# A change to a kernel

A Trainium2 kernel in raw Bass. Each change is traced through the code before it is run; then its result is given, and at the end why.

## The inputs

From the reference program:

~~~python
kernel_name = 'mk_xattn_ffn_d1_seqx_r4_be12e7'
~~~

The reference program's inputs, by name, type and shape:

~~~text
x: float32 [128, 128, 256]
ctx_768: float32 [128, 128, 192]
mask_BxS2_bf1: bool [128, 128]
L0_xattn_Wq: float32 [256, 256]
L0_xattn_Wk: float32 [192, 256]
L0_xattn_Wv: float32 [192, 256]
L0_xattn_Wo: float32 [256, 256]
L0_ffn_Wg: float32 [256, 16]
L0_ffn_bg: float32 [16]
L0_ffn_W1: float32 [16, 256, 1024]
L0_ffn_b1: float32 [16, 1024]
L0_ffn_W2: float32 [16, 1024, 256]
L0_ffn_b2: float32 [16, 256]
~~~

## The kernel

This version passes the check below. Parts that the changes do not touch are left out, as marked.

~~~python
from contextlib import ExitStack
import concourse.bass as bass
from concourse import mybir
F32 = mybir.dt.float32
F32R = mybir.dt.float32r
BF16 = mybir.dt.bfloat16
I32 = mybir.dt.int32
U8 = mybir.dt.uint8
ALU = mybir.AluOpType
ACT = mybir.ActivationFunctionType
AX_X = mybir.AxisListType.X
P = 128
B, S, D = 128, 128, 256
C = 192
CK = C // 2
H, HD = 16, 16
E, HID, CAP = 16, 1024, 1024
G = 4
NG = B // G
T = G * S
NT = B * S
DC = D // P
# ... lines 23 to 28 left out
VW = HD + 1
ROW = D + 4
MC = HID // P
NH = 2 * E
HS = CAP // 2
class Step:
    def __init__(self, c, j=None):
        self.c, self.j = c, j
    def has(self, d, n=NG):
        return self.j is not None or 0 <= self.c + d < n
    def n(self, per, d, k=0):
        const = per * (self.c + d) + k
        return const if self.j is None else self.j * (2 * per) + const
    def half(self, per, d, k=0):
        const = per * ((self.c + d) // 2) + k
        return const if self.j is None else self.j * per + const
    def par(self, d):
        return (self.c + d) % 2
def wait_apart(eng, sem, value):
    eng.wait_ge(sem, value)
    if not isinstance(value, int):
        eng.nop(nofuse=True)
def matmul_split(nc, out, a, b, first, last):
    nc.tensor.matmul(out, a[0], b[0], start=first, stop=False)
    nc.tensor.matmul(out, a[1], b[0], start=False, stop=False)
    return nc.tensor.matmul(out, a[0], b[1], start=False, stop=last)
class Chain:
    def __init__(self, eng, sem, per_loop=0):
        self.eng, self.sem, self.n, self.per_loop, self.j = eng, sem, 0, per_loop, None
    def mark(self, ins):
        ins.then_inc(self.sem, 1)
        self.n += 1
        return self.n
    def wait(self, n, apart=False):
        value = n if self.j is None else self.j * self.per_loop + n
        if apart:
            wait_apart(self.eng, self.sem, value)
        else:
            self.eng.wait_ge(self.sem, value)
    def link(self, ins, apart=False):
        self.wait(self.mark(ins), apart)
# ... lines 70 to 74 left out
def steps(eng, do, chain=None, first=-3, loop=(1, 13), last=NG):
# ... lines 76 to 87 left out
def attention_phase(nc, io, dr, sem):
    with ExitStack() as ctx:
        def sb(name, shape, dt=F32):
            return ctx.enter_context(nc.sbuf_tensor(name, shape, dt))
        def ps(name, shape, dt=F32):
            return ctx.enter_context(nc.psum_tensor(name, shape, dt))
        ident = sb("ident", [P, P])
        before = sb("before", [P, P], BF16)
        ones = sb("ones", [P, P], BF16)
        onesf = sb("onesf", [P, P])
# ... lines 98 to 107 stand in the diff
        exp_scale = sb("exp_scale", [P, B])
        group_scale = [sb(f"group_scale{i}", [P, G]) for i in range(2)]
        empty_row = sb("empty_row", [P, ROW])
# ... lines 111 to 118 stand in the diff
        Ks = [sb(f"Ks{i}", [P, H, T], BF16) for i in range(2)]
        V = [sb(f"V{i}", [P, G, H * VW + 16]) for i in range(2)]
        M = sb("M", [P, G, H])
        Mparts = sb("Mparts", [H, 2, T], BF16)
# ... lines 123 to 129 stand in the diff
        x2T = sb("x2T", [P, DC, T])
        st1 = sb("st1", [P, G, 6])
        ag1 = sb("ag1", [P, G, 2])
# ... lines 133 to 137 left out
        lg = sb("lg", [P, G, E])
        lmax = sb("lmax", [P, G])
        hit = sb("hit", [P, G, E])
        best = sb("best", [P, G])
# ... lines 142 to 153 left out
        psA = [ps(f"psA{i}", [P, T]) for i in range(2)]
        psS1 = [ps(f"psS1{i}", [P, G, S]) for i in range(2)]
        psS2 = [ps(f"psS2{i}", [P, G, S]) for i in range(2)]
        psAV = ps("psAV", [P, G, S])
        psO = ps("psO", [P, T])
        def flat(bank):
            return bank[:].rearrange("p g s -> p (g s)")
# ... lines 161 to 167 stand in the diff
        out_sb = io["out"].rearrange("b s d -> s b d")
        weights_loaded = sem("weights_loaded")
# ... lines 170 to 175 left out
        dve_const = sem("dve_const")
# ... lines 177 to 187 left out
        mT_done, v_done, xT_done, cT_done, qk_done, x2T_done, lg_done, pos_done = (
# ... lines 189 to 200 stand in the diff
        low_ready, rstd1_ready, rstd2_ready = (sem(x) for x in ("low_ready", "rstd1_ready", "rstd2_ready"))
        block = ctx.enter_context(nc.Block())
        @block.sync
# ... lines 204 to 213 stand in the diff
            wait_apart(sp, empty_ready, 1)
            rows = dr["rows"].rearrange("(p r) n -> p r n", p=P)
            sp.dma_start(rows, empty_row[:].rearrange("p (r n) -> p r n", r=1).broadcast_to([P, NT // P, ROW])).then_inc(rows_emptied, 16)
# ... lines 217 to 271 left out
        def _(pool):
# ... lines 273 to 287 left out
            def step(st):
# ... lines 289 to 295 left out
                if st.has(2):
                    for i in range(2 * DC):
                        wait_apart(pool, middle_kept, st.n(2 * DC, 2, i + 1))
                        part, c = parts[i // DC], i % DC
# ... lines 300 to 316 left out
        @block.scalar
# ... lines 318 to 324 stand in the diff
                    act.wait_ge(parts_stored[st.par(1)], st.half(64, 1, 64))
                nc.scalar.copy(parts[i // DC][:, i % DC, 0, :], qk_bank[i]).then_inc(high_kept, 1)
# ... lines 327 to 367 stand in the diff
                        if c == 0 and st.has(-2):
                            act.wait_ge(lg_done, st.n(1, -1))
# ... lines 370 to 376 stand in the diff
                            act.wait_ge(s2_done, st.n(16, 0, 4 * t + k + 1))
                            if k == 0 and (t >= 2 or st.has(-1)):
                                act.wait_ge(av_done, st.n(G, 0, t - 1))
                            if t == 0 and k == 0:
                                act.wait_ge(scale_ready, st.n(1, 0, 1))
                            nc.scalar.activation(
                                PT[t % 2][:, 4 * k:4 * k + 4, :], psS2[k % 2][:], ACT.Exp,
# ... lines 384 to 390 stand in the diff
                            on_turned_back(st, 0, t - 2)
                    if t >= 1 and st.has(0):
                        act.wait_ge(av_done, st.n(G, 0, t))
                        nc.scalar.copy(OT[:], psAV[:]).then_inc(ot_kept, 1)
            steps(act, step)
        @block.vector
        def _(dve):
# ... lines 398 to 409 left out
            chain.link(nc.vector.tensor_copy(PT[0][:, 0, :], mask8))
            nc.vector.tensor_scalar(maskrow[:], PT[0][:, 0, :], 1.0, BIG, ALU.subtract, ALU.mult).then_inc(maskrow_ready, 1)
            chain.link(nc.vector.tensor_reduce(anyrow[:], PT[0][:, 0, :], AX_X, ALU.max))
# ... lines 413 to 423 stand in the diff
            nc.vector.tensor_copy(exp_scale[:], psS2[0][:, 0, :]).then_inc(any_spread, 1)
            dve.wait_ge(any_spread, 2)
            def invert(st, d, b):
                dve.wait_ge(o_turned, st.n(G, d, b + 1))
                return chain.mark(nc.vector.reciprocal(inv[:], psO[:].rearrange("p (h w) -> p h w", w=32)[:, :, HD]))
            def norm(st, d, b, inverted):
                chain.wait(inverted)
                nc.vector.tensor_tensor(On[:], psO[:].rearrange("p (h w) -> p h w", w=32)[:, :, 0:HD],
                                        inv[:].rearrange("p (h w) -> p h w", w=1).broadcast_to([P, H, HD]),
                                        ALU.mult).then_inc(norm_done, 1)
            def add_residual(st, d, b):
                p = st.par(d)
# ... lines 436 to 442 stand in the diff
            def maxima(st, t, k):
                if st.has(1) and t < G:
                    dve.wait_ge(s1_done, st.n(16, 1, 4 * t + k + 1))
                    if t == 0 and k == 0 and st.has(0):
                        dve.wait_ge(mT_done, st.n(1, 1))
                    nc.vector.tensor_reduce(M[:, t, 4 * k:4 * k + 4], psS1[k % 2][:], AX_X, ALU.max).then_inc(max_done, 1)
            def leave_rest(st, i):
                dve.wait_ge(high_kept, st.n(4, 2, i + 1))
                if i >= 2 or st.has(1):
# ... lines 452 to 457 stand in the diff
                return a[:].rearrange("p (g e) -> p g e", e=1).broadcast_to([P, G, E])
            def step(st):
                p1, p3 = st.par(-1), st.par(3)
                route = st.has(-1)
                if st.has(0):
                    if st.has(-2):
                        wait_apart(dve, exp_done, st.n(16, -1))
                    nc.vector.tensor_copy(group_scale[st.par(0)][:], exp_scale[:, bass.ds(st.n(G, 0), G)]).then_inc(scale_ready, 1)
# ... lines 466 to 485 stand in the diff
                        dve.wait_ge(x2T_done, st.n(2, -1))
                    for b in range(G):
# ... lines 488 to 594 stand in the diff
                        dve.wait_ge(xT_done, st.n(2, 3))
                    for b in range(G):
                        last = normalise(xn[:, b, :], x_in[p3][:, b, :], ag1[:, b, 0:1], rstd1[:, b:b + 1])
# ... lines 598 to 607 left out
        def _(pe):
            pe.wait_ge(any_ready, 1)
            nc.tensor.matmul(psS2[0][:, 0, :], onesf[:], PT[0][:, 1, :], start=True, stop=True).then_inc(any_spread, 1)
            pe.wait_ge(dve_const, 1)
# ... lines 612 to 644 stand in the diff
                    last = nc.tensor.transpose(bank[0:cols, b * P:(b + 1) * P], src[:, b, at:at + cols], ident[:])
                last.then_inc(done, 1)
# ... lines 647 to 652 stand in the diff
                        last = nc.tensor.transpose(psA[0][0:H, b * P:(b + 1) * P], M[:, b, :], ident[:])
                    last.then_inc(mT_done, 1)
                if st.has(-1):
                    turn_on(st, -1, G - 2)
                if st.has(1):
# ... lines 658 to 709 stand in the diff
# ... lines 710 to 720 left out
            def scores_by_key(st, t, k):
                if not st.has(0) or t == G:
                    return
                if t == 0 and k == 0:
                    pe.wait_ge(mrows_loaded[st.par(0)], st.half(32, 0, 32))
                if t == 0 and k < 2 and st.has(2):
                    pe.wait_ge(rest_ready, st.n(4, 2, 1 + 2 * k))
                elif t or k >= 2 or st.has(-1):
                    pe.wait_ge(exp_done, st.n(16, 0, 4 * t + k - 1))
                p, r = st.par(0), KROWS + 3
                for i in range(4):
                    h = 4 * k + i
                    last = nc.tensor.matmul(psS2[k % 2][:, i, :], Ks[p][0:r, h, t * S:(t + 1) * S],
                                            Qs[p][0:r, h, t * S:(t + 1) * S], start=True, stop=True)
                last.then_inc(s2_done, 1)
            def scores_by_query(st, t, k):
                if not st.has(1) or t == G:
# ... lines 738 to 747 stand in the diff
                    pe.wait_ge(max_done, st.n(16, 1, 4 * t + k - 1))
                p, r = st.par(1), KROWS + 1
                for i in range(4):
                    h = 4 * k + i
                    last = nc.tensor.matmul(psS1[k % 2][:, i, :], Qs[p][0:r, h, t * S:(t + 1) * S],
                                            Ks[p][0:r, h, t * S:(t + 1) * S], start=True, stop=True)
                last.then_inc(s1_done, 1)
            def weigh_values(st, t, k):
# ... lines 756 to 760 left out
                if k == 0 and (t >= 2 or st.has(-1)):
                    pe.wait_ge(ot_kept, st.n(G, 0, t - 1))
# ... lines 763 to 766 left out
                if k == 3:
# ... lines 768 to 778 stand in the diff
                        positions(st)
                    scores_by_key(st, t, 1)
# ... lines 781 to 784 left out
                    if result and t < G:
                        turn_on(st, 0, t - 2)
                    scores_by_query(st, t, 2)
# ... lines 788 to 795 stand in the diff
        def sb(name, shape, dt=F32):
            return ctx.enter_context(nc.sbuf_tensor(name, shape, dt))
        def ps(name, shape, dt=F32):
            return ctx.enter_context(nc.psum_tensor(name, shape, dt))
        NS = HS // P
        ident = sb("ident2", [P, P])
# ... lines 802 to 806 left out
        w1 = [[sb(f"w1_{n}{i}", [P, DC, HID], F32R) for n in ("high", "low")] for i in range(2)]
        w2 = [[sb(f"w2_{n}{i}", [P, MC, D], F32R) for n in ("high", "low")] for i in range(2)]
        b2 = [sb(f"b2_{i}", [P, D]) for i in range(2)]
        rows = [sb(f"rows{i}", [P, NS, ROW]) for i in range(2)]
        ids = [sb(f"ids{i}", [P, NS], I32) for i in range(2)]
        xe = sb("xe", [P, NS, D])
        xeT = [[sb(f"xeT_{n}{i}", [P, DC, HS], F32R) for n in ("high", "low")] for i in range(2)]
        hf = [sb(f"hf{i}", [P, HS]) for i in range(2)]
        h = [sb(f"h_{n}", [P, MC, HS], F32R) for n in ("high", "low")]
# ... lines 816 to 822 left out
        rows_loaded = [sem(f"rows_loaded{i}") for i in range(2)]
# ... lines 824 to 828 left out
        xe_ready, xeT_done, xeT_high_ready, xeT_ready, h_done, hf_kept, h_high_ready, h_ready = (
            sem(x) for x in ("xe_ready", "xeT_done", "xeT_high_ready", "xeT_ready", "h_done", "hf_kept",
                             "h_high_ready", "h_ready"))
# ... lines 832 to 834 left out
        class Half(Step):
            def n(self, per, d, k=0):
                const = per * (self.c + d) + k
                return const if self.j is None else self.j * (4 * per) + const
            def half(self, per, d, k=0):
                const = per * ((self.c + d) // 2) + k
                return const if self.j is None else self.j * (2 * per) + const
# ... lines 842 to 858 left out
        def _(sp):
# ... lines 860 to 882 left out
            for p in range(2):
                wait_apart(sp, scattered[p], 16 * NS * NH // 2)
        @block.gpsimd
        def _(pool):
            nc.gpsimd.memset(ident[:], 0.0).then_inc(ident_zero, 1)
            wait_apart(pool, ident_zero, 1)
# ... lines 889 to 903 stand in the diff
                    for s in range(NS):
# ... lines 905 to 950 left out
        def _(dve):
# ... lines 952 to 954 left out
            def low(part, whole, high):
                return nc.vector.tensor_tensor(part, whole, high.bitcast(F32), ALU.subtract)
# ... lines 957 to 968 left out
            def low_of_xe(st, d):
                p = st.par(d)
                for c in range(DC):
                    dve.wait_ge(xeT_high_ready, st.n(2, d, c + 1))
                    low(xeT[p][1][:, c, :], psT[c][:], xeT[p][0][:, c, :]).then_inc(xeT_ready, 1)
            for i in range(4):
                low_of_weights(Half(0), 0, i)
            def do(st):
                if st.has(1, NH):
                    p = st.par(1)
# ... lines 979 to 988 stand in the diff
                    p = st.par(0)
                    if st.has(-2, NH):
                        dve.wait_ge(scattered[p], st.half(16 * NS, 0))
# ... lines 992 to 1041 left out
def build(nc, io):
    dr = {
        "rows": nc.dram_tensor("rows_dram", [NT, ROW], F32, kind="Internal").ap(),
        "qparts": nc.dram_tensor("qparts_dram", [2, 3, D, T], BF16, kind="Internal").ap(),
        "kparts": nc.dram_tensor("kparts_dram", [2, 3, D, T], BF16, kind="Internal").ap(),
        "maskrow": nc.dram_tensor("maskrow_dram", [B, S], BF16, kind="Internal").ap(),
    }
    with ExitStack() as ctx:
        def sem(name):
            return ctx.enter_context(nc.semaphore(name))
# ... lines 1052 to 1059 left out
    arrays, io = {}, {}
# ... lines 1061 to 1065 left out
        io[name] = nc.dram_tensor(f"in_{name}", a.shape, _mybir.dt.from_np(a.dtype), kind="ExternalInput").ap()
    io["out"] = nc.dram_tensor("out_dram", (B, S, D), F32, kind="ExternalOutput").ap()
    build(nc, io)
    result = _run(nc, [arrays], core_ids=[0])
    return result.results[0]["out_dram"]
~~~

## The check

Each version is built for the chip and then run in the instruction-level simulator with its race detector on. The run must end, and the outputs must be finite and agree with the reference within bounds. A version can fail by a data race, a semaphore race, a deadlock, NaN or inf, wrong values, a read of memory that it has not written, or a refusal by the build. The simulator fills memory that was never written with NaN and refuses most reads of bytes that still belong to an earlier tile.

## Change 1, to the kernel above

~~~diff
--- before.py
+++ after.py
@@ -98,10 +98,10 @@
         half_neg = sb("half_neg", [P, G])
         first_e = sb("first_e", [P, E])
         gate_bias = sb("gate_bias", [P, E])
-        wq = sb("wq", [P, DC, D])
-        wk = sb("wk", [CK, 2, D])
-        wv = sb("wv", [CK, 2, D])
-        wo = sb("wo", [P, DC, D])
+        wq = [sb(f"wq_{n}", [P, DC, D], F32R) for n in ("high", "low")]
+        wk = [sb(f"wk_{n}", [CK, 2, D], F32R) for n in ("high", "low")]
+        wv = [sb(f"wv_{n}", [CK, 2, D], F32R) for n in ("high", "low")]
+        wo = [sb(f"wo_{n}", [P, DC, D], F32R) for n in ("high", "low")]
         wg = sb("wg", [P, DC, P])
         maskrow = sb("maskrow", [B, S], BF16)
         anyrow = sb("anyrow", [B, 1])
@@ -111,8 +111,8 @@
         x_in = [sb(f"x_in{i}", [P, G, D]) for i in range(2)]
         c_in = [sb(f"c_in{i}", [P, G, C]) for i in range(2)]
         xn = sb("xn", [P, G, D])
-        xT = sb("xT", [P, DC, T])
-        cT = [sb(f"cT{i}", [CK, 2, T]) for i in range(2)]
+        xT = [sb(f"xT_{n}", [P, DC, T], F32R) for n in ("high", "low")]
+        cT = [[sb(f"cT_{n}{i}", [CK, 2, T], F32R) for n in ("high", "low")] for i in range(2)]
         parts = [sb(f"parts{i}", [P, DC, 3, T], BF16) for i in range(2)]
         rest = [sb(f"rest{i}", [P, T]) for i in range(2)]
         Qs = [sb(f"Qs{i}", [P, H, T], BF16) for i in range(2)]
@@ -123,7 +123,7 @@
         PT = [sb(f"PT{i}", [P, H, S]) for i in range(2)]
         OT = sb("OT", [P, G, S])
         On = sb("On", [P, H, HD])
-        OnT = sb("OnT", [P, DC, S])
+        OnT = [sb(f"OnT_{n}", [P, DC, S], F32R) for n in ("high", "low")]
         inv = sb("inv", [P, H])
         xr = [sb(f"xr{i}", [P, G, ROW]) for i in range(2)]
         xn2 = sb("xn2", [P, G, D])
@@ -161,7 +161,8 @@
         v_bank = (psA[1][:], flat(psS1[0]))
         xT_bank = (flat(psS1[1]), flat(psS2[0]))
         cT_bank = (flat(psS2[1]), psA[0][:])
-        x2T_bank = (psA[1][:], flat(psS1[0]))
+        x2T_bank = (psA[1][:], psO[:])
+        result_bank = (psA[0], psA[0], psO, psO)
         qk_bank = (flat(psS2[0]), flat(psS1[1]), flat(psS2[1]), psA[0][:])
         x2d = io["x"].rearrange("b s d -> s b d")
         c2d = io["ctx_768"].rearrange("b s d -> s b d")
@@ -189,12 +190,13 @@
             sem(x) for x in ("mT_done", "v_done", "xT_done", "cT_done", "qk_done", "x2T_done", "lg_done", "pos_done"))
         s1_done, s2_done, av_done, o_turned, on_turned, wo_done = (
             sem(x) for x in ("s1_done", "s2_done", "av_done", "o_turned", "on_turned", "wo_done"))
-        v_kept, xT_kept, cT_kept, high_kept, middle_kept, x2T_kept, exp_done, ot_kept, onT_kept, expl_done = (
-            sem(x) for x in ("v_kept", "xT_kept", "cT_kept", "high_kept", "middle_kept", "x2T_kept", "exp_done", "ot_kept",
-                             "onT_kept", "expl_done"))
+        v_kept, high_kept, middle_kept, x2T_kept, exp_done, ot_kept, expl_done = (
+            sem(x) for x in ("v_kept", "high_kept", "middle_kept", "x2T_kept", "exp_done", "ot_kept", "expl_done"))
+        xT_high_kept, cT_high_kept, onT_high_kept = (sem(x) for x in ("xT_high_kept", "cT_high_kept", "onT_high_kept"))
         xn_ready, xn2_ready, stats1, rest_ready, max_done, mparts_ready, norm_done, x1_done, stats2, lg_kept, oh_ready, route_ready, pos_kept = (
             sem(x) for x in ("xn_ready", "xn2_ready", "stats1", "rest_ready", "max_done", "mparts_ready", "norm_done", "x1_done", "stats2",
                              "lg_kept", "oh_ready", "route_ready", "pos_kept"))
+        xT_ready, cT_ready, onT_ready = (sem(x) for x in ("xT_ready", "cT_ready", "onT_ready"))
         scale_ready = sem("scale_ready")
         dve_chain = sem("dve_chain")
         pool_chain = sem("pool_chain")
@@ -204,10 +206,9 @@
         def _(sp):
             sp.dma_start(x_in[0][:], x2d[:, 0:G, :]).then_inc(x_loaded[0], 16)
             sp.dma_start(c_in[0][:], c2d[:, 0:G, :]).then_inc(c_loaded[0], 16)
-            sp.dma_start(xT[:, :, 0:D], io["L0_xattn_Wq"].rearrange("(c p) n -> p c n", p=P)).then_inc(weights_loaded, 16)
-            sp.dma_start(cT[0][:, :, 0:D], io["L0_xattn_Wk"].rearrange("(c p) n -> p c n", p=CK)).then_inc(weights_loaded, 16)
-            sp.dma_start(wv[:], io["L0_xattn_Wv"].rearrange("(c p) n -> p c n", p=CK)).then_inc(weights_loaded, 16)
-            sp.dma_start(wo[:], io["L0_xattn_Wo"].rearrange("(c p) n -> p c n", p=P)).then_inc(weights_loaded, 16)
+            for staged, name, rows in ((xn[:, 0:2, :], "L0_xattn_Wq", P), (xn2[0:CK, 0:2, :], "L0_xattn_Wk", CK),
+                                       (xn[0:CK, 2:4, :], "L0_xattn_Wv", CK), (xn2[:, 2:4, :], "L0_xattn_Wo", P)):
+                sp.dma_start(staged, io[name].rearrange("(c p) n -> p c n", p=rows)).then_inc(weights_loaded, 16)
             sp.dma_start(gate_bias[:], io["L0_ffn_bg"].rearrange("(a n) -> a n", a=1).broadcast_to([P, E])).then_inc(weights_loaded, 16)
             sp.dma_start(lg[:, 0:DC, :], io["L0_ffn_Wg"].rearrange("(c p) n -> p c n", p=P)).then_inc(weights_loaded, 16)
             sp.dma_start(M[:, :, :].rearrange("p g h -> p (g h)").bitcast(U8)[:, 0:S], io["mask_BxS2_bf1"]).then_inc(mask_loaded, 16)
@@ -318,7 +319,7 @@
         def _(act):
             def on_turned_back(st, d, b):
                 act.wait_ge(on_turned, st.n(G, d, b + 1))
-                nc.scalar.copy(OnT[:].rearrange("p c s -> p (c s)"), psO[:, 0:D]).then_inc(onT_kept, 1)
+                nc.scalar.copy(OnT[0][:].rearrange("p c s -> p (c s)"), result_bank[b][:, 0:D]).then_inc(onT_high_kept, 1)
             def high(st, i):
                 act.wait_ge(qk_done, st.n(4, 2, i + 1))
                 if i == 0 and st.has(1):
@@ -327,41 +328,45 @@
             def middle(st, i):
                 act.wait_ge(rest_ready, st.n(4, 2, i + 1))
                 nc.scalar.copy(parts[i // DC][:, i % DC, 1, :], rest[i % 2][:]).then_inc(middle_kept, 1)
+            def keep_values(st, i):
+                act.wait_ge(v_done, st.n(2, 1, i + 1))
+                if i == 0 and st.has(-1):
+                    act.wait_ge(av_done, st.n(G, 0))
+                if i == 0:
+                    act.wait_ge(dve_const, 1)
+                dst = V[st.par(1)][:, 2 * i:2 * i + 2, 0:H * VW].rearrange("p b (h w) -> p b h w", w=VW)
+                for b in range(2):
+                    last = nc.scalar.copy(dst[:, b, :, 0:HD], v_bank[i][:, b * D:(b + 1) * D].rearrange("p (h w) -> p h w", w=HD))
+                last.then_inc(v_kept, 1)
+            def high_of_x(st, c):
+                act.wait_ge(xT_done, st.n(2, 2, c + 1))
+                if c == 0 and st.has(1):
+                    act.wait_ge(qk_done, st.n(4, 2))
+                nc.scalar.copy(xT[0][:, c, :], xT_bank[c]).then_inc(xT_high_kept, 1)
+            def high_of_c(st, c):
+                act.wait_ge(cT_done, st.n(2, 2, c + 1))
+                nc.scalar.copy(cT[st.par(2)][0][:, c, :], cT_bank[c][0:CK, :]).then_inc(cT_high_kept, 1)
             def step(st):
                 if st.has(-1):
                     on_turned_back(st, -1, G - 2)
                 if st.has(1):
-                    p = st.par(1)
-                    for i in range(2):
-                        act.wait_ge(v_done, st.n(2, 1, i + 1))
-                        if i == 0 and st.has(-1):
-                            act.wait_ge(av_done, st.n(G, 0))
-                        if i == 0:
-                            act.wait_ge(dve_const, 1)
-                        dst = V[p][:, 2 * i:2 * i + 2, 0:H * VW].rearrange("p b (h w) -> p b h w", w=VW)
-                        for b in range(2):
-                            last = nc.scalar.copy(dst[:, b, :, 0:HD], v_bank[i][:, b * D:(b + 1) * D].rearrange("p (h w) -> p h w", w=HD))
-                        last.then_inc(v_kept, 1)
-                if st.has(2):
-                    for c in range(DC):
-                        act.wait_ge(xT_done, st.n(2, 2, c + 1))
-                        if c == 0:
-                            act.wait_ge(dve_const, 1)
-                            if st.has(1):
-                                act.wait_ge(qk_done, st.n(4, 2))
-                        nc.scalar.copy(xT[:, c, :], xT_bank[c]).then_inc(xT_kept, 1)
+                    keep_values(st, 0)
+                if st.has(2):
+                    high_of_x(st, 0)
+                    high_of_x(st, 1)
+                    high_of_c(st, 0)
+                if st.has(1):
+                    keep_values(st, 1)
                 if st.has(-1):
                     on_turned_back(st, -1, G - 1)
                 if st.has(2):
-                    p = st.par(2)
-                    for c in range(2):
-                        act.wait_ge(cT_done, st.n(2, 2, c + 1))
-                        nc.scalar.copy(cT[p][:, c, :], cT_bank[c][0:CK, :]).then_inc(cT_kept, 1)
+                    high_of_c(st, 1)
                     high(st, 0)
                     high(st, 1)
                     middle(st, 0)
                     high(st, 2)
                     middle(st, 1)
+                    high(st, 3)
                 if st.has(-1):
                     for c in range(DC):
                         act.wait_ge(x2T_done, st.n(2, -1, c + 1))
@@ -370,7 +375,6 @@
                         nc.scalar.copy(x2T[:, c, :], x2T_bank[c]).then_inc(x2T_kept, 1)
                 if st.has(2):
                     middle(st, 2)
-                    high(st, 3)
                 for t in range(G + 1):
                     for k in range(4):
                         if st.has(0) and t < G:
@@ -384,7 +388,7 @@
                                 scale=group_scale[st.par(0)][:, t:t + 1]).then_inc(exp_done, 1)
                         if t == 0 and k == 0 and st.has(2):
                             middle(st, 3)
-                        if t == 1 and k == 1 and st.has(-1):
+                        if t == 2 and k == 1 and st.has(-1):
                             act.wait_ge(oh_ready, st.n(1, 0))
                             nc.scalar.activation(expl[:], lg[:], ACT.Exp).then_inc(expl_done, 1)
                         if k == 2 and 2 <= t < G and st.has(0):
@@ -413,11 +417,20 @@
             dve.wait_ge(pool_const2, 2)
             nc.vector.tensor_scalar(PT[0][:, 1, :], ident[:], anyrow[:, 0:1], SCALE, ALU.mult, ALU.mult).then_inc(any_ready, 1)
             dve.wait_ge(weights_loaded, 96)
-            for c in range(DC):
-                nc.vector.tensor_copy(wq[:, c, :].rearrange("p (d h) -> p d h", h=H),
-                                      xT[:, c, 0:D].rearrange("p (h d) -> p d h", d=HD))
-                nc.vector.tensor_copy(wk[:, c, :].rearrange("p (d h) -> p d h", h=H),
-                                      cT[0][:, c, 0:D].rearrange("p (h d) -> p d h", d=HD))
+            weights = ((wq, xn[:, 0:2, :], True), (wk, xn2[0:CK, 0:2, :], True), (wv, xn[0:CK, 2:4, :], False),
+                       (wo, xn2[:, 2:4, :], False))
+            def ordered(w, permute):
+                return w.rearrange("p (h d) -> p d h", d=HD) if permute else w
+            def blocks(w, permute):
+                return w.rearrange("p (d h) -> p d h", h=H) if permute else w
+            for w, staged, permute in weights:
+                for c in range(2):
+                    last = nc.vector.tensor_copy(blocks(w[0][:, c, :], permute), ordered(staged[:, c, :], permute))
+            chain.link(last)
+            for w, staged, permute in weights:
+                for c in range(2):
+                    nc.vector.tensor_tensor(blocks(w[1][:, c, :], permute), ordered(staged[:, c, :], permute),
+                                            blocks(w[0][:, c, :].bitcast(F32), permute), ALU.subtract)
             chain.link(nc.vector.tensor_copy(wg[:, :, 0:E], lg[:, 0:DC, :]))
             dve.sem_inc(dve_const, 1)
             dve.wait_ge(any_spread, 1)
@@ -436,7 +449,7 @@
                 dve.wait_ge(wo_done, st.n(G, d, b + 1))
                 if b == 0:
                     dve.wait_ge(xr_loaded[p], st.half(16, d, 16))
-                nc.vector.tensor_tensor(xr[p][:, b, 0:D], psO[:, 0:D], xr[p][:, b, 0:D], ALU.add).then_inc(x1_done, 1)
+                nc.vector.tensor_tensor(xr[p][:, b, 0:D], result_bank[b][:, D:2 * D], xr[p][:, b, 0:D], ALU.add).then_inc(x1_done, 1)
             def stats_of_x1(st, d, b):
                 dve.wait_ge(x1_done, st.n(G, d, b + 1))
                 return chain.mark(nc.vector.bn_stats(st2[:, b, :], xr[st.par(d)][:, b, 0:D]))
@@ -452,6 +465,19 @@
                     dve.wait_ge(low_ready, st.n(4, 2, i - 1))
                 nc.vector.tensor_tensor(rest[i % 2][:], qk_bank[i], parts[i // DC][:, i % DC, 0, :],
                                         ALU.subtract).then_inc(rest_ready, 1)
+            def low(part, whole, high):
+                return nc.vector.tensor_tensor(part, whole, high.bitcast(F32), ALU.subtract)
+            def low_of_x(st, c):
+                dve.wait_ge(xT_high_kept, st.n(2, 2, c + 1))
+                low(xT[1][:, c, :], xT_bank[c], xT[0][:, c, :]).then_inc(xT_ready, 1)
+            def low_of_c(st, c):
+                dve.wait_ge(cT_high_kept, st.n(2, 2, c + 1))
+                a = cT[st.par(2)]
+                low(a[1][:, c, :], cT_bank[c][0:CK, :], a[0][:, c, :]).then_inc(cT_ready, 1)
+            def low_of_on(st, d, b):
+                dve.wait_ge(onT_high_kept, st.n(G, d, b + 1))
+                low(OnT[1][:].rearrange("p c s -> p (c s)"), result_bank[b][:, 0:D],
+                    OnT[0][:].rearrange("p c s -> p (c s)")).then_inc(onT_ready, 1)
             def normalise(out, x, mean, rstd):
                 return nc.vector.tensor_scalar(out, x, mean, rstd, ALU.subtract, ALU.mult)
             def spread(a):
@@ -466,20 +492,36 @@
                     dve.wait_ge(mT_done, st.n(1, 0, 1))
                     if st.has(-1):
                         dve.wait_ge(mrows_loaded[st.par(-1)], st.half(32, -1, 32))
-                    chain.link(nc.vector.tensor_scalar(Mparts[:, 0, :], psA[0][0:H, :], -1.0, None, ALU.mult))
+                    n = chain.mark(nc.vector.tensor_scalar(Mparts[:, 0, :], psA[0][0:H, :], -1.0, None, ALU.mult))
+                if st.has(-1):
+                    low_of_on(st, -1, G - 2)
+                if st.has(0):
+                    chain.wait(n)
                     nc.vector.scalar_tensor_tensor(out=Mparts[:, 1, :], in0=psA[0][0:H, :], scalar=-1.0,
                                                    in1=Mparts[:, 0, :], op0=ALU.mult, op1=ALU.subtract).then_inc(mparts_ready, 1)
+                if st.has(2):
+                    low_of_x(st, 0)
                 if st.has(-1):
                     add_residual(st, -1, G - 2)
+                if st.has(2):
+                    low_of_x(st, 1)
+                    low_of_c(st, 0)
+                if st.has(-1):
+                    n = invert(st, -1, G - 1)
                     stats_of_x1(st, -1, G - 2)
-                    norm(st, -1, G - 1, invert(st, -1, G - 1))
+                    norm(st, -1, G - 1, n)
+                    low_of_on(st, -1, G - 1)
+                if st.has(2):
+                    low_of_c(st, 1)
+                    leave_rest(st, 0)
+                if st.has(-1):
                     add_residual(st, -1, G - 1)
                     chain.wait(stats_of_x1(st, -1, G - 1), apart=True)
                     for b in range(G):
                         last = nc.vector.bn_aggr(ag2[:, b, :], st2[:, b, :])
                     last.then_inc(stats2, 1)
                 if st.has(2):
-                    leave_rest(st, 0)
+                    leave_rest(st, 1)
                 if st.has(-1):
                     dve.wait_ge(rstd2_ready, st.n(1, 0))
                     if st.has(-2):
@@ -488,107 +530,110 @@
                         last = normalise(xn2[:, b, :], xr[p1][:, b, 0:D], xr[p1][:, b, D + 2:D + 3], xr[p1][:, b, D + 3:D + 4])
                     last.then_inc(xn2_ready, 1)
                 if st.has(2):
-                    leave_rest(st, 1)
                     leave_rest(st, 2)
                     leave_rest(st, 3)
-                if route:
-                    dve.wait_ge(lg_done, st.n(1, 0))
-                    nc.vector.tensor_tensor(lg[:], psA[1][:].rearrange("p (g e) -> p g e", e=P)[:, :, 0:E],
-                                            gate_bias[:].rearrange("p (g e) -> p g e", g=1).broadcast_to([P, G, E]),
-                                            ALU.add).then_inc(lg_kept, 1)
-                maxima(st, 0, 0)
-                if route:
-                    dve.wait_ge(lg_kept, st.n(1, 0))
-                    n = chain.mark(nc.vector.tensor_reduce(lmax[:], lg[:], AX_X, ALU.max))
-                maxima(st, 0, 1)
-                if route:
-                    chain.wait(n)
-                    n = chain.mark(nc.vector.tensor_tensor(hit[:], lg[:], spread(lmax), ALU.is_equal))
-                maxima(st, 0, 2)
-                if route:
-                    chain.wait(n)
-                    n = chain.mark(nc.vector.tensor_tensor(
-                        hit[:], hit[:], first_e[:].rearrange("p (g e) -> p g e", g=1).broadcast_to([P, G, E]), ALU.mult))
-                maxima(st, 0, 3)
-                if route:
-                    chain.wait(n)
-                    n = chain.mark(nc.vector.tensor_reduce(best[:], hit[:], AX_X, ALU.max))
                 def stats_of_x(t):
                     if st.has(3):
                         if t == 0:
                             dve.wait_ge(x_loaded[p3], st.half(16, 3, 16))
                         return chain.mark(nc.vector.bn_stats(st1[:, t, :], x_in[p3][:, t, :]))
+                maxima(st, 0, 0)
+                maxima(st, 0, 1)
+                if route:
+                    dve.wait_ge(lg_done, st.n(1, 0))
+                    nc.vector.tensor_tensor(lg[:], psA[1][:].rearrange("p (g e) -> p g e", e=P)[:, :, 0:E],
+                                            gate_bias[:].rearrange("p (g e) -> p g e", g=1).broadcast_to([P, G, E]),
+                                            ALU.add).then_inc(lg_kept, 1)
+                maxima(st, 0, 2)
+                if route:
+                    dve.wait_ge(lg_kept, st.n(1, 0))
+                    n = chain.mark(nc.vector.tensor_reduce(lmax[:], lg[:], AX_X, ALU.max))
+                maxima(st, 0, 3)
+                if route:
+                    chain.wait(n)
+                    n = chain.mark(nc.vector.tensor_tensor(hit[:], lg[:], spread(lmax), ALU.is_equal))
                 stats_of_x(0)
                 maxima(st, 1, 0)
+                if route:
+                    chain.wait(n)
+                    n = chain.mark(nc.vector.tensor_tensor(
+                        hit[:], hit[:], first_e[:].rearrange("p (g e) -> p g e", g=1).broadcast_to([P, G, E]), ALU.mult))
+                maxima(st, 1, 1)
+                if route:
+                    chain.wait(n)
+                    n = chain.mark(nc.vector.tensor_reduce(best[:], hit[:], AX_X, ALU.max))
+                maxima(st, 1, 2)
                 if route:
                     chain.wait(n)
                     n = chain.mark(nc.vector.tensor_tensor(onehot[:], hit[:], spread(best), ALU.is_equal))
                     nc.vector.tensor_tensor(lg[:], lg[:], spread(lmax), ALU.subtract).then_inc(oh_ready, 1)
-                maxima(st, 1, 1)
+                stats_of_x(1)
+                maxima(st, 1, 3)
                 if route:
                     chain.wait(n)
                     n = chain.mark(nc.vector.tensor_reduce(count[:], onehot[:].rearrange("p g e -> p e g"), AX_X, ALU.add))
-                maxima(st, 1, 2)
+                maxima(st, 2, 0)
+                if st.has(0):
+                    m = invert(st, 0, 0)
+                stats_of_x(2)
+                if st.has(0):
+                    norm(st, 0, 0, m)
+                maxima(st, 2, 1)
                 if route:
                     chain.wait(n)
                     counted = chain.mark(nc.vector.tensor_tensor(seenf[:], seenf[:], count[:], ALU.add))
-                maxima(st, 1, 3)
-                stats_of_x(1)
-                maxima(st, 2, 0)
-                if st.has(0):
-                    n = invert(st, 0, 0)
-                stats_of_x(2)
-                if st.has(0):
-                    norm(st, 0, 0, n)
-                maxima(st, 2, 1)
+                maxima(st, 2, 2)
+                if st.has(0):
+                    low_of_on(st, 0, 0)
+                maxima(st, 2, 3)
                 if route:
                     dve.wait_ge(pos_done, st.n(1, 0))
                     nc.vector.tensor_tensor(posx[:], psA[1][:, 0:G * E].rearrange("p (g e) -> p g e", e=E), onehot[:],
                                             ALU.mult).then_inc(pos_kept, 1)
                     chain.wait(counted)
                     nc.vector.tensor_copy(seen[:], seenf[:])
-                maxima(st, 2, 2)
+                maxima(st, 3, 0)
+                if st.has(0):
+                    m = invert(st, 0, 1)
+                all_stats = stats_of_x(3)
+                if st.has(0):
+                    norm(st, 0, 1, m)
+                    add_residual(st, 0, 0)
+                maxima(st, 3, 1)
                 if route:
                     dve.wait_ge(pos_kept, st.n(1, 0))
                     n = chain.mark(nc.vector.tensor_reduce(pos[:], posx[:], AX_X, ALU.add))
                     m = chain.mark(nc.vector.tensor_scalar(slotf[:], best[:], -float(CAP), float(CAP * E), ALU.mult, ALU.add))
-                maxima(st, 2, 3)
+                if st.has(3):
+                    chain.wait(all_stats, apart=True)
+                    for b in range(G):
+                        last = nc.vector.bn_aggr(ag1[:, b, :], st1[:, b, :])
+                    last.then_inc(stats1, 1)
+                if st.has(0):
+                    stats_of_x1(st, 0, 0)
+                maxima(st, 3, 2)
                 if route:
                     chain.wait(m)
                     nc.vector.tensor_scalar(over[:], pos[:], float(CAP), NOWHERE, ALU.is_ge, ALU.mult)
                     n = chain.mark(nc.vector.tensor_tensor(slotf[:], slotf[:], pos[:], ALU.add))
                 if st.has(0):
-                    add_residual(st, 0, 0)
-                maxima(st, 3, 0)
-                if st.has(0):
-                    m = invert(st, 0, 1)
-                all_stats = stats_of_x(3)
-                if st.has(0):
-                    norm(st, 0, 1, m)
-                maxima(st, 3, 1)
-                if st.has(3):
-                    if st.j is None or st.has(3):
-                        chain.wait(all_stats, apart=True)
-                    for b in range(G):
-                        last = nc.vector.bn_aggr(ag1[:, b, :], st1[:, b, :])
-                    last.then_inc(stats1, 1)
-                if st.has(0):
-                    stats_of_x1(st, 0, 0)
+                    low_of_on(st, 0, 1)
+                maxima(st, 3, 3)
                 if route:
                     chain.wait(n)
                     nc.vector.tensor_tensor(sloti[p1][:], slotf[:], over[:], ALU.add)
                     dve.wait_ge(expl_done, st.n(1, 0))
                     n = chain.mark(nc.vector.tensor_reduce(esum[:], expl[:], AX_X, ALU.add))
-                maxima(st, 3, 2)
+                if st.has(0):
+                    m = invert(st, 0, 2)
                 if route:
                     chain.wait(n)
                     nc.vector.reciprocal(xr[p1][:, :, D], esum[:])
                     nc.vector.tensor_copy(xr[p1][:, :, D + 1], token[:])
                     nc.vector.tensor_scalar(token[:], token[:], float(T), None, ALU.add).then_inc(route_ready, 1)
-                maxima(st, 3, 3)
-                if st.has(0):
+                if st.has(0):
+                    norm(st, 0, 2, m)
                     add_residual(st, 0, 1)
-                    norm(st, 0, 2, invert(st, 0, 2))
                 if st.has(3):
                     dve.wait_ge(rstd1_ready, st.n(1, 4))
                     if st.has(2):
@@ -612,33 +657,42 @@
             pe.wait_ge(any_spread, 2)
             def turn_o(st, d, b):
                 pe.wait_ge(ot_kept, st.n(G, d, b + 1))
-                if b >= 1 or st.has(d - 1):
+                if b == G - 1:
                     pe.wait_ge(x1_done, st.n(G, d, b))
+                elif b >= 1:
+                    pe.wait_ge(norm_done, st.n(G, d, b))
                 for g in range(4):
                     last = nc.tensor.transpose(psO[:, g * P:(g + 1) * P], OT[:, g, :], ident[:])
                 last.then_inc(o_turned, 1)
             def turn_on(st, d, b):
                 pe.wait_ge(norm_done, st.n(G, d, b + 1))
+                if b == 0 and st.has(2):
+                    pe.wait_ge(rest_ready, st.n(4, 2, 4))
+                if b == 1:
+                    pe.wait_ge(x1_done, st.n(G, d, b))
                 for c in range(DC):
-                    last = nc.tensor.transpose(psO[:, c * P:(c + 1) * P], On[:, c * 8:(c + 1) * 8, :].rearrange("p h w -> p (h w)"), ident[:])
+                    last = nc.tensor.transpose(result_bank[b][:, c * P:(c + 1) * P],
+                                               On[:, c * 8:(c + 1) * 8, :].rearrange("p h w -> p (h w)"), ident[:])
                 last.then_inc(on_turned, 1)
             def project(st, d, b):
-                pe.wait_ge(onT_kept, st.n(G, d, b + 1))
+                pe.wait_ge(onT_ready, st.n(G, d, b + 1))
                 for c in range(DC):
-                    last = nc.tensor.matmul(psO[:, 0:D], OnT[:, c, :], wo[:, c, :], start=(c == 0), stop=(c == DC - 1))
+                    last = matmul_split(nc, result_bank[b][:, D:2 * D], [a[:, c, :] for a in OnT],
+                                        [w[:, c, :] for w in wo], c == 0, c == DC - 1)
                 last.then_inc(wo_done, 1)
             def queries_keys(st, i):
                 w, a = ((wq, xT), (wk, cT[st.par(2)]))[i // DC]
                 m = (i % DC) * P
                 for c in range(2):
-                    last = nc.tensor.matmul(qk_bank[i], w[:, c, m:m + P], a[:, c, :], start=(c == 0), stop=(c == 1))
+                    last = matmul_split(nc, qk_bank[i], [part[:, c, m:m + P] for part in w],
+                                        [part[:, c, :] for part in a], c == 0, c == 1)
                 last.then_inc(qk_done, 1)
             def values(st, i):
                 for b in range(2):
                     for c in range(2):
                         at = (2 * i + b) * S
-                        last = nc.tensor.matmul(v_bank[i][:, b * D:(b + 1) * D], cT[st.par(1)][:, c, at:at + S], wv[:, c, :],
-                                                start=(c == 0), stop=(c == 1))
+                        last = matmul_split(nc, v_bank[i][:, b * D:(b + 1) * D], [a[:, c, at:at + S] for a in cT[st.par(1)]],
+                                            [w[:, c, :] for w in wv], c == 0, c == 1)
                 last.then_inc(v_done, 1)
             def turn(bank, src, cols, at, done):
                 for b in range(G):
@@ -647,6 +701,8 @@
             def between_scores(st):
                 if st.has(1):
                     pe.wait_ge(rest_ready, st.n(4, 2))
+                if st.has(-1):
+                    pe.wait_ge(x1_done, st.n(G, -1, 2))
                 if st.has(0):
                     pe.wait_ge(max_done, st.n(16, 1))
                     for b in range(G):
@@ -658,52 +714,52 @@
                     if st.has(-2):
                         pe.wait_ge(pos_kept, st.n(1, -1))
                     values(st, 0)
-                if st.has(-1):
-                    project(st, -1, G - 2)
-                if st.has(1):
-                    values(st, 1)
-                if st.has(-1):
-                    turn_o(st, -1, G - 1)
                 if st.has(2):
                     pe.wait_ge(xn_ready, st.n(1, 2, 1))
                     turn(xT_bank[0], xn, P, 0, xT_done)
+                if st.has(-1):
+                    project(st, -1, G - 2)
+                if st.has(2):
+                    p = st.par(2)
                     if st.has(-1):
                         pe.wait_ge(exp_done, st.n(16, 0))
                     turn(xT_bank[1], xn, P, P, xT_done)
-                if st.has(-1):
-                    turn_on(st, -1, G - 1)
-                if st.has(2):
-                    p = st.par(2)
                     pe.wait_ge(c_loaded[p], st.half(16, 2, 16))
                     turn(cT_bank[0], c_in[p], CK, 0, cT_done)
+                if st.has(-1):
+                    turn_o(st, -1, G - 1)
+                if st.has(1):
+                    values(st, 1)
+                if st.has(-1):
+                    turn_on(st, -1, G - 1)
+                if st.has(2):
                     if st.has(0):
                         pe.wait_ge(mparts_ready, st.n(1, 0, 1))
                     turn(cT_bank[1], c_in[p], CK, CK, cT_done)
+                    pe.wait_ge(xT_ready, st.n(2, 2, 2))
+                    queries_keys(st, 0)
                 if st.has(-1):
                     project(st, -1, G - 1)
                 if st.has(2):
-                    pe.wait_ge(xT_kept, st.n(2, 2, 2))
-                    queries_keys(st, 0)
                     queries_keys(st, 1)
-                    pe.wait_ge(cT_kept, st.n(2, 2, 2))
+                    pe.wait_ge(cT_ready, st.n(2, 2, 2))
                     queries_keys(st, 2)
+                    queries_keys(st, 3)
                 if st.has(-1):
                     pe.wait_ge(xn2_ready, st.n(1, 0))
                     if st.has(1):
-                        pe.wait_ge(v_kept, st.n(2, 1, 2))
+                        pe.wait_ge(v_kept, st.n(2, 1, 1))
                     elif st.has(-2):
                         pe.wait_ge(pos_kept, st.n(1, -1))
                     turn(x2T_bank[0], xn2, P, 0, x2T_done)
                     turn(x2T_bank[1], xn2, P, P, x2T_done)
-                if st.has(2):
-                    queries_keys(st, 3)
-                if st.has(-1):
-                    pe.wait_ge(x2T_kept, st.n(2, 0))
-                    for b in range(G):
-                        for c in range(DC):
-                            last = nc.tensor.matmul(psA[1][:, b * P:(b + 1) * P], x2T[:, c, b * P:(b + 1) * P], wg[:, c, :],
-                                                    start=(c == 0), stop=(c == DC - 1))
-                    last.then_inc(lg_done, 1)
+            def gate_scores(st):
+                pe.wait_ge(x2T_kept, st.n(2, 0))
+                for b in range(G):
+                    for c in range(DC):
+                        last = nc.tensor.matmul(psA[1][:, b * P:(b + 1) * P], x2T[:, c, b * P:(b + 1) * P], wg[:, c, :],
+                                                start=(c == 0), stop=(c == DC - 1))
+                last.then_inc(lg_done, 1)
             def positions(st):
                 pe.wait_ge(oh_ready, st.n(1, 0))
                 if st.has(-2):
@@ -738,10 +794,7 @@
                     return
                 if t == 0 and k == 0:
                     pe.wait_ge(stack_loaded[st.par(1)], st.half(160, 1, 160))
-                    if st.has(-1):
-                        pe.wait_ge(x2T_kept, st.n(2, 0))
-                    else:
-                        pe.wait_ge(v_kept, st.n(2, 1, 2))
+                    pe.wait_ge(v_kept, st.n(2, 1, 2))
                 elif t == 0 and k == 1 and st.has(2):
                     pe.wait_ge(rest_ready, st.n(4, 2, 2))
                 elif t or k >= 2:
@@ -768,11 +821,18 @@
                     last.then_inc(av_done, 1)
             def step(st):
                 between_scores(st)
-                for t in range(G + 1):
+                for k in range(4):
+                    if k == 2 and st.has(-1):
+                        gate_scores(st)
+                    scores_by_key(st, 0, k)
+                    scores_by_query(st, 0, k)
+                for t in range(1, G + 1):
                     result = st.has(0) and t >= 2
                     scores_by_key(st, t, 0)
                     scores_by_query(st, t, 0)
                     weigh_values(st, t, 0)
+                    if result and t >= 3:
+                        project(st, 0, t - 3)
                     if result:
                         turn_o(st, 0, t - 2)
                     if t == 2 and st.has(-1):
@@ -788,8 +848,6 @@
                     scores_by_key(st, t, 3)
                     weigh_values(st, t, 3)
                     scores_by_query(st, t, 3)
-                    if result and t < G:
-                        project(st, 0, t - 2)
             steps(pe, step)
 def expert_phase(nc, io, dr, sem):
     with ExitStack() as ctx:
@@ -889,15 +947,6 @@
             nc.gpsimd.affine_select(out=ident[:], in_=ident[:], compare_op=ALU.not_equal, fill=1.0, base=0,
                                     pattern=[[-1, P]], channel_multiplier=1).then_inc(ident_ready, 1)
             def do(st):
-                if st.has(1, NH):
-                    p = st.par(1)
-                    wait_apart(pool, rows_loaded[p], st.half(16, 1, 16))
-                    if st.has(0, NH):
-                        wait_apart(pool, xeT_done, st.n(2, 1))
-                    for s in range(NS):
-                        last = nc.gpsimd.tensor_scalar(xe[:, s, :], rows[p][:, s, 0:D], rows[p][:, s, D + 2:D + 3],
-                                                       rows[p][:, s, D + 3:D + 4], ALU.subtract, ALU.mult)
-                    last.then_inc(xe_ready, 1)
                 if st.has(0, NH):
                     p = st.par(0)
                     wait_apart(pool, out_ready, st.n(1, 0, 1))
@@ -979,10 +1028,20 @@
                     if st.has(-1, NH):
                         wait_apart(dve, h_high_ready, st.n(MC, 0))
                     nc.vector.tensor_copy(bias[p][:], b1T[:, bass.ds(st.expert(MC, 1), MC)]).then_inc(bias_ready, 1)
-                if st.has(0, NH):
-                    for m in range(MC):
+                for m in range(MC):
+                    if st.has(0, NH):
                         dve.wait_ge(h_high_ready, st.n(MC, 0, m + 1))
                         low(h[1][:, m, :], hf[m % 2][:], h[0][:, m, :]).then_inc(h_ready, 1)
+                    if st.has(1, NH) and m >= MC - NS:
+                        s = m - (MC - NS)
+                        if s == 0:
+                            dve.wait_ge(rows_loaded[p], st.half(16, 1, 16))
+                            if st.has(0, NH):
+                                dve.wait_ge(xeT_done, st.n(2, 1))
+                        last = nc.vector.tensor_scalar(xe[:, s, :], rows[p][:, s, 0:D], rows[p][:, s, D + 2:D + 3],
+                                                       rows[p][:, s, D + 3:D + 4], ALU.subtract, ALU.mult)
+                        if s == NS - 1:
+                            last.then_inc(xe_ready, 1)
                 if st.has(1, NH):
                     low_of_xe(st, 1)
                 if st.has(0, NH):
~~~

### Trace

1. Hunks in order.
- wq, wk, wv, wo, xT, cT and OnT become F32R high/low pairs.
- x2T_bank[1] moves from psS1[0] to psO. New `result_bank = (psA[0], psA[0], psO, psO)`.
- Semaphores xT_kept, cT_kept, onT_kept split into *_high_kept and *_ready.
- Weights are staged in xn and xn2 instead of xT, cT, wv, wo.
- ACT: high copies, V copies reordered, `high(st, 3)` earlier, expl moved to t == 2.
- DVE: weight split, add_residual reads columns D:2D, low_of_x/c/on added, step reordered.
- PE: new waits in turn_o/turn_on, matmul_split, new order, gate_scores, project delayed.
- Expert phase: xe normalise moves from Pool to DVE.

2. SBUF space, attention phase, bytes per partition. Weights 8×2048 = 16384; xT 8192; cT 16384; OnT 2048; Qs+Ks 65536; V 2×4608 = 9216; PT 16384; parts 12288; rest 4096; x_in 8192; c_in 6144; xn, xn2, x2T 12288; xr 8320; OT 2048; On 1024; Mparts 2048; wg 1024; empty_row 1040; constants about 3500. The sum is about 196 KB against about 208 KiB (212992). Lines 133–137 and 142–153 hold further tiles, whose names in use are routing and statistics tiles. The printed part fits with over 16 KB spare.

3. Operands. F32R is written by ACT copies, DVE tensor_copy and tensor_tensor into SBUF; no DMA casts, since staging is F32 into F32. Each low() has one PSUM input. The SBUF inputs of the weight subtraction all start at partition 0. In project, `start=True` on columns D:2D clears the bits of the whole bank, but columns 0:D were already read (onT_ready) and nothing accumulates there.

4. Weight staging. `dve.wait_ge(weights_loaded, 96)` covers six DMAs of 16. High copies end in `chain.link(last)` before the subtractions; the wg link precedes `dve_const`. DVE later rewrites xn and xn2 itself, after that link. The `dve_const` wait dropped from the xT copy goes with xT no longer being staging.

5. psA[0] over step c (group g = c). Writers and readers in order:
- mT transpose: follows `x1_done >= 4(c-1)+2`, so add_residual(c-1, 1) has read D:2D. low_of_on(c-1, 1) precedes it on DVE.
- cT_bank[1]: waits mparts_ready c+1. At c = -2, -1 nothing precedes but rest_ready.
- queries_keys(3): follows `cT_ready >= 2(c+2)+2`.
- turn_on(b=0): waits rest_ready 4(c+2)+4, the last leave_rest. For c = 30, 31 only the Mparts reads remain; they precede norm(0) on DVE, and norm_done is waited.
- project(0) at t = 3 waits onT_ready 4c+1; turn_on(1) waits x1_done 4c+1; project(1) at t = 4 waits onT_ready 4c+2.
Is there a cycle? DVE at t = 3: maxima(3,0), invert(1), norm(1), add_residual(0). PE issues project(0) before turn_o(1), so wo_done is available. Closed.

6. psO. turn_o(1) waits norm_done 4c+1, turn_o(2) waits 4c+2; turn_on(c-1, 2) waits norm_done for b = 2; project(2) waits onT_ready; turn_o(3) waits x1_done 4(c-1)+3. The x2T turn into psO waits xn2_ready, raised after add_residual(3). Does turn_o(c, 0), now without the x1_done wait for b == 0, overwrite x2T unread? gate_scores waits `x2T_kept >= 2c` earlier on PE, which covers both copies. At c = 0 there is no earlier user.

7. psS1[1], psS2. xT_bank[0] follows max_done 16(c+1); xT_bank[1] and cT_bank[0] follow exp_done 16c. queries_keys(0) and (1) follow xT_ready 2, (2) follows cT_ready 2. Removing the x2T_kept wait from scores_by_query is sound because psS1[0] now only holds V, guarded by v_kept 2. values(1) into psS1[0] at c = -1 has no earlier reader; at c ≥ 0 max_done covers it.

8. psA[1]. values(0) waits pos_kept; the x2T turn waits v_kept 2(c+1)+1, the copy of v_bank[0]; gate_scores waits x2T_kept; positions waits oh_ready, downstream of lg_kept. Ordered.

9. SBUF pairs. ACT's high_of_x waits qk_done 4(c+2); DVE's low follows through xT_high_kept. cT[par] overwrite: cT_done implies values of the previous step were issued earlier on PE, and the Trainium skill, PSUM page, states that matmuls complete in program order. OnT high for b = 1 follows on_turned(1), after project(0); b = 2 follows project(1) at t = 4; b = 3 follows project(2); the next b = 0 follows project(3). On: norm(b+1) follows o_turned(b+1). For b+1 = 3, PE issues turn_on(2) before turn_o(3); for 1 and 2 turn_on(b) is at the previous t. Closed.

10. Deadlock in the between part. ACT: onT(2), keep(0), highx(0,1), highc(0), keep(1), onT(3), highc(1), high 0, 1, middle 0, high 2, middle 1, high 3. PE order supplies on_turned, v0, xT0, xT1, cT0, v1, on_turned(3), cT1, qk0. DVE: low_on(2), low_x(0), residual(2), low_x(1), low_c(0), invert/norm(3), low_on(3), low_c(1), rest(0), residual(3), rest(1). PE's project(3) needs low_on(3), available; qk2 needs low_c(1), available. middle(1) needs rest(1), after residual(3), whose project(3) precedes qk1. rest(2) follows normalise xn2, which waits rstd2_ready from lines 289–295, left out. PE's x2T turn waits only xn2_ready. middle(2) follows the x2T copies; rest(3) needs high(3), now earlier, and low_ready from middle(1). No cycle.

11. Deadlock in routing. maxima(0,0) and (0,1) precede the lg_done wait; gate_scores at k = 2 precedes scores_by_query(0,2). oh_ready is raised after maxima(1,2); positions sits at t = 2; ACT waits oh_ready at t = 2, k = 1 after exp 9, and nothing before oh_ready on DVE needs that exp. pos_done is waited after maxima(2,3). low_of_on(0) follows maxima(2,2); turn_on(0) comes before scores_by_query(t,2), and ACT copies at k == 2. Lines 756–787 are partly left out.

12. DVE same-engine hazards. The Trainium skill, VectorE page, warns that consecutive DVE operations are not read-after-write safe. Mparts mark and wait keep `n` across low_of_on. `over` is written before the marked slotf add, waited through n. `chain.wait(m)` after the slotf mark: m was used by norm(1) before being reassigned. esum uses n, invert(2) uses m; both waits are in place. The number of chain marks per step is unchanged.

13. The order of stats and rstd on Pool: stats1 still comes late in t = 3 and stats2 in the between part, as before. expl is rewritten after oh_ready of the next step, following the esum read; lg is rewritten after route work that waited expl_done.

14. Expert phase. MC = 8, NS = 4, so s = 0..3 at m = 4..7. Both Pool waits carry over: rows_loaded and xeT_done 2(c+1), raised by transposes that low_of_xe of the previous step already waited on. `p` is par(1) when used. Is rows[p] reloaded while DVE reads it? The reload lines 860–882 are left out; xe_ready is still raised once per step with the same count, and the scatter from the same half follows out_ready downstream of it.

15. Weighing. No printed access lacks an ordering and no cycle was found. The riskiest new access is turn_o(b=0) writing psO over x2T_bank[1], closed by `pe.wait_ge(x2T_kept, st.n(2, 0))` in gate_scores. Residual risk lies in the unprinted Pool and PE lines and in the size of the reordering. The forecast is a pass.

Verdict before the run: it passes the check (chance of passing: 66 in 100).

### Result

The version passed the check.

## Why change 1 passed

A near version failed with a data race:

~~~text
PsumBankConflict: PSUM bank conflict (core 0): PE WRITE(psA0) and the earlier DVE READ(psA0) both use PSUM bank 0, partitions 0-31, and nothing orders them: the earlier instruction is DVE instruction #135 and engine PE is only synchronized with DVE instructions through #134.
Prior Instruction I-1909 : DVE TensorTensor wait:S[xr_loaded0]>=16 out=[dt.float32@xr0_set:[[1040, 128], [1, 256]]] in=[dt.float32@psA0_set+256:[[512, 128], [1, 256]], dt.float32@xr0_set:[[1040, 128], [1, 256]]] op=AluOpType.add  update:S[x1_done]++1
[cut]
~~~

From that version to this one:

~~~diff
--- before.py
+++ after.py
@@ -669,4 +669,6 @@
                 if b == 0 and st.has(2):
                     pe.wait_ge(rest_ready, st.n(4, 2, 4))
+                if b == 1:
+                    pe.wait_ge(x1_done, st.n(G, d, b))
                 for c in range(DC):
                     last = nc.tensor.transpose(result_bank[b][:, c * P:(c + 1) * P],
@@ -675,6 +677,4 @@
             def project(st, d, b):
                 pe.wait_ge(onT_ready, st.n(G, d, b + 1))
-                if b == 1:
-                    pe.wait_ge(x1_done, st.n(G, d, b))
                 for c in range(DC):
                     last = matmul_split(nc, result_bank[b][:, D:2 * D], [a[:, c, :] for a in OnT],
~~~

The weak place is psA[0], which `result_bank` gives to both b = 0 and b = 1. `add_residual` for b = 0 reads `result_bank[b][:, D:2 * D]` on DVE, and `turn_on` for b = 1 transposes into columns 0:D of the same bank. The columns are disjoint, but the Trainium skill, PSUM page, states that two engines on one bank and quadrant collide even at different addresses, and the message applies that rule.

`norm_done` does not cover this pair, because DVE issues `norm(st, 0, 1, m)` just before `add_residual(st, 0, 0)`. The line that orders it is `if b == 1: pe.wait_ge(x1_done, st.n(G, d, b))` in `turn_on`, value 4c+1, raised by that add.

The near version had this wait in `project` instead, which guards only the matmuls into D:2D, issued at t = 4, after the transposes at t = 3. Its message fits. I-1909 reads `psA0_set+256` (D = 256), waits `xr_loaded0>=16` (b = 0, first group) and raises `x1_done`. PE was synchronized through DVE #134, likely the norm, and the add is #135. The PE write is cut from the message; in the printed code the next PE write into psA[0] after `project` for b = 0 is the `turn_on` transpose for b = 1, and the two versions differ only in whether the wait stands before it. With the wait in `turn_on`, `project` for b = 1 comes later on the PE queue and needs none.

On a chip. No chip run of this version is shown, and a pass in the simulator leaves that open.

The trace in hindsight. Step 5 decided it: "turn_on(1) waits x1_done 4c+1" is the line the near version lacked. Step 15 named `turn_o` over `x2T_bank[1]` as riskiest instead; that closure through `x2T_kept` holds in the code.

Step 7 has one false phrase, "psS1[0] now only holds V": `scores_by_query` also writes it for k = 0 and 2. Its conclusion stands, since x2T left that bank. Step 10 is false where it says that the x2T turn "waits only xn2_ready": it also waits `v_kept`, or `pos_kept` in the last steps, and step 8 names the `v_kept` wait. Both are raised before that point, so no cycle follows. The sum of step 2 recounts to 196156 bytes.

Step 10 rested on left-out lines for `rstd2_ready` and `low_ready`, step 11 for part of the PE loop, step 13 for the Pool order, step 14 for the `rows` reload. The pass settles these doubts, and the space doubt, for the build and the simulator only.

To carry over. When a change packs two results into different columns of one PSUM bank, check that the first PE write into that bank, transposes included, waits for the other engine's last read of any column of it. A wait on the later matmul that reuses the same columns comes too late.
